# A change to a kernel

A Trainium2 kernel in Tile for eight cores. Each change is traced through the code before it is run; then its result is given, and at the end why.

## The inputs

From the reference program:

~~~python
kernel_name = 'mk_adj_preln_d4_adj_r2_6d8cc0'
~~~

The reference program's inputs, by name, type and shape, before any split over the cores:

~~~text
x: bfloat16 [64, 128, 64]
adj: bfloat16 [64, 128, 128]
L1_gnn_W1: bfloat16 [128, 192]
L1_gnn_b1: bfloat16 [192]
L1_gnn_W2: bfloat16 [192, 64]
L1_gnn_b2: bfloat16 [64]
L2_gnn_gamma: bfloat16 [64]
L2_gnn_beta: bfloat16 [64]
L2_gnn_W: bfloat16 [64, 64]
L2_gnn_b: bfloat16 [64]
L3_gnn_W: bfloat16 [64, 64]
L3_gnn_a: bfloat16 [128, 1]
~~~

## The kernel

This version passes the check below. Lines that stand in the diff are not repeated here, as marked.

~~~python
from concourse import mybir, bass
from concourse.kernels.custom_comms.mesh import tile_mesh_allgather_device
F32 = mybir.dt.float32
BF = mybir.dt.bfloat16
I32 = mybir.dt.int32
OP = mybir.AluOpType
AF = mybir.ActivationFunctionType
X = mybir.AxisListType.X
NG = 8
NP = 4
SHARD = ("core_a", "core_b", "hbm")
ALL = [list(range(8))]
CHUNKS = [
    [(0, 4, 128)],
    [(4, 4, 128)],
    [(8, 4, 128)],
    [(12, 4, 128)],
    [(16, 3, 92), (19, 4, 50)],
    [(23, 12, 16)],
]
def input_shard_spec():
    return {"x": (SHARD, None, None), "adj": (SHARD, None, None)}
def kernel(tc, ins, outs):
    nc = tc.nc
    V, S, G, T = nc.vector, nc.scalar, nc.gpsimd, nc.tensor
    goff = {}
    cw = []
    e = 0
    for ch in CHUNKS:
        c0 = e
        for (s0, ns, n) in ch:
            goff[s0] = e
            e += ns * n
        cw.append((c0, e - c0))
    E = e
    cnt = [sum(ns for ch in CHUNKS for (s0, ns, n) in ch if n > j) for j in range(128)]
    HS = [slice(0, 4), slice(4, 8)]
    with tc.tile_pool(name="c", bufs=1) as C, \
# ... lines 39 to 89 stand in the diff
        V.memset(c128[:], 128.0)
        inv128 = C.tile([128, 128], BF, name="inv128")
        V.memset(inv128[:], 1.0 / 128)
# ... lines 93 to 99 stand in the diff
        pidx = C.tile([128, 1], F32, name="pidx")
        G.iota(pidx[:], pattern=[[0, 1]], base=0, channel_multiplier=1, allow_small_or_imprecise_dtypes=True)
        iota = C.tile([128, 128], BF, name="iota")
        G.iota(iota[:], pattern=[[1, 128]], base=0, channel_multiplier=0, allow_small_or_imprecise_dtypes=True)
        niota = C.tile([128, 128], BF, name="niota")
        V.tensor_scalar(niota[:], iota[:], -1.0, None, OP.mult)
        tri = C.tile([128, 128], BF, name="tri")
        G.affine_select(out=tri[:], in_=ones[:], compare_op=OP.is_ge, fill=0.0, base=0,
                        pattern=[[1, 128]], channel_multiplier=-1)
        ncnt = C.tile([128, 128], BF, name="ncnt")
        j = 0
        while j < 128:
            k = j
            while k < 128 and cnt[k] == cnt[j]:
# ... lines 114 to 119 stand in the diff
            q = slice(64 * hh, 64 * hh + 64)
            G.tensor_copy(nwu[q, hh, :], wsum[q, 0:128])
            G.tensor_copy(nwu[q, 2, q], wsum[q, 128:192])
        b1f = C.tile([128, 2], F32, name="b1f")
        G.tensor_copy(b1f[:], cols[:, 0:2])
        nb1 = C.tile([128, 2], F32, name="nb1")
        G.tensor_scalar(nb1[:], cols[:, 0:2], -1.0, None, OP.mult)
        w2n = C.tile([128, 64], BF, name="w2n")
        G.tensor_scalar(w2n[:], w2s[:], -1.0, None, OP.mult)
        def big(name):
            return C.tile([128, NG, 128], BF, name=name)
        m, at, mt, ct, pt, pm, mtp, rt, mbias, ast, asc = [big(n) for n in
            ("m", "at", "mt", "ct", "pt", "pm", "mtp", "rt", "mbias", "ast", "asc")]
        nemp = C.tile([128, NP, 3, 128], BF, name="nemp")
        ohs = [C.tile([128, 4, E], BF, name="oh%d" % h) for h in range(2)]
        key = C.tile([128, NG], F32, name="key")
        d = C.tile([128, NG], F32, name="d")
        rdeg = C.tile([128, NG], F32, name="rdeg")
        lnd = C.tile([128, NG], F32, name="lnd")
        sd = C.tile([128, NG], F32, name="sd")
# ... lines 140 to 197 stand in the diff
            T.matmul(p[:], lhsT=ones[:], rhs=mtp[:, hs, :], start=True, stop=False)
            T.matmul(p[:], lhsT=inv128[:], rhs=ncnt[:].unsqueeze(1).to_broadcast([128, 4, 128]), start=False, stop=True)
            pv = p[:].rearrange("p (a t) k -> p a t k", t=2)
            S.activation(nemp[:, 2 * h:2 * h + 2, 0:2, :], pv, AF.Relu, scale=-1.0)
            for i in range(2):
                q = slice(64 * i, 64 * i + 64)
# ... lines 204 to 221 stand in the diff
                T.matmul(pc[:, i:i + 1], lhsT=at[:, 4 * h + i, :], rhs=ones[:, 0:1], start=True, stop=True)
# ... lines 223 to 240 stand in the diff
        S.copy(w1t[:], pw[:])
        pw = ps([128, 64])
        for hh in range(2):
            T.matmul(pw[64 * hh:64 * hh + 64, :], lhsT=w1t[:], rhs=w2s[:], start=True, stop=True)
# ... lines 245 to 256 stand in the diff
        resm = C.tile([128, 2, 128], BF, name="resm")
        KB = 16
        fmk = C.tile([128, KB * 256], BF, name="fmk")
        fnb = C.tile([128, 3, KB], BF, name="fnb")
        ft = C.tile([128, KB, 128], F32, name="ft")
        state = {}
        def setup(pr):
            gp = (2 * pr, 2 * pr + 1)
            hh = h1[pr // 2]
            l0 = (2 * pr) % 4
            pT = ps([128, 128], BF)
            T.transpose(pT[:], hh[:, l0:l0 + 2, :], ident[:])
            hT = W.tile([128, 128], BF, name="hT")
            S.copy(hT[:], pT[:])
            pX = ps([128, 128])
            for i in range(2):
                T.matmul(pX[64 * i:64 * i + 64, :], lhsT=hh[:, l0 + i, :], rhs=pm[:, gp[i], :], start=True, stop=True)
            xp = W.tile([128, 128], BF, name="xp")
            S.copy(xp[:], pX[:])
            pV = ps([128, 512])
            T.matmul(pV[:], lhsT=hT[:], rhs=wv[:], start=True, stop=True)
            nv = nva[:, pr]
            S.activation(nv.rearrange("p t h -> p (t h)"), pV[:, 0:384], AF.Copy, scale=-1.0)
            vw = W.tile([128, 2, 64], BF, name="vw")
            V.tensor_tensor(vw[:], bc[:, 0:1, :].to_broadcast([128, 2, 64]),
                            pV[:, 384:512].rearrange("p (g o) -> p g o", g=2), OP.subtract)
            pU = ps([128, 3, 128])
            for t in range(3):
                T.matmul(pU[:, t, :], lhsT=nwu[:, t, :], rhs=xp[:], start=True, stop=True)
            nu = nua[:, pr]
            S.activation(nu[:, 0:2, :], pU[:, 0:2, :], AF.Identity, bias=nb1[:, 0:1], scale=-1.0)
# ... lines 288 to 298 stand in the diff
                G.dma_start(out=dnv[:], in_=nva[:, pr])
                G.memset(acc[:], 0.0)
                for k0 in range(0, 128, KB):
                    G.dma_start(out=fmk[:], in_=dmk[k0:k0 + KB, :, :].rearrange("k g r -> (k g r)").unsqueeze(0).to_broadcast([128, KB * 256]))
                    with nc.allow_non_contiguous_dma(reason="fallback columns"):
                        for i in range(2):
                            G.dma_start(out=fnb[:, i, :], in_=dnv[k0:k0 + KB, i, 0:128].rearrange("k h -> h k"))
                            G.dma_start(out=fnb[64 * i:64 * i + 64, 2, :], in_=dnv[k0:k0 + KB, i, 128:192].rearrange("k h -> h k"))
                    fm = fmk[:].rearrange("p (k g r) -> p k g r", g=2, r=128)
                    for t in range(3):
                        ub = nua[:, pr, t, :].unsqueeze(1).to_broadcast([128, KB, 128])
                        vb = fnb[:, t, :].unsqueeze(2).to_broadcast([128, KB, 128])
                        G.tensor_tensor(ft[:], vb, ub, OP.subtract)
                        G.tensor_scalar(ft[:], ft[:], 0.0, None, OP.max)
                        if t < 2:
                            G.tensor_tensor(ft[:], ft[:], vb, OP.subtract)
                            G.tensor_tensor(ft[:], ft[:], fm[:, :, t, :], OP.mult)
                        else:
                            for i in range(2):
                                q = slice(64 * i, 64 * i + 64)
                                G.tensor_tensor(ft[q], ft[q], fm[q, :, i, :], OP.mult)
                        w = KB
                        while w > 1:
                            w //= 2
                            G.tensor_tensor(ft[:, 0:w, :], ft[:, 0:w, :], ft[:, w:2 * w, :], OP.add)
                        G.tensor_tensor(acc[:, t, :], acc[:, t, :], ft[:, 0, :], OP.add)
                G.tensor_tensor(cr[:], cr[:], acc[:], OP.add)
        def main(pr, hooks):
            gp = (2 * pr, 2 * pr + 1)
            oh = ohs[pr // 2]
            l0 = (2 * pr) % 4
            nv, nu = nva[:, pr], nua[:, pr]
            xp, vw, cr = state[pr]
            R = PR.tile([128, 4, 128], F32, tag="R", name="R")
            first = [True, True]
            def red(i, lhsT, rhs, ns, n, stop=False):
                T.matmul(R[64 * i:64 * i + 64, 0:ns, 0:n], lhsT=lhsT, rhs=rhs, start=first[i], stop=stop, skip_group_check=True)
                first[i] = False
            def blocks(ch, c0):
                for (s0, ns, n) in ch:
                    o = goff[s0] - c0
                    for b in range(0, ns, 4):
                        k = min(4, ns - b)
                        yield o + b * n, k, n
            for ci, ch in enumerate(CHUNKS):
                c0, w = cw[ci]
                pg0 = ps([128, 512])
                for i in range(2):
                    T.matmul(pg0[64 * i:64 * i + 64, 0:w], lhsT=nv[:, 0, 64 * i:64 * i + 64], rhs=oh[:, l0, c0:c0 + w], start=True, stop=True)
                pg1 = ps([128, 512])
                for i in range(2):
                    T.matmul(pg1[64 * i:64 * i + 64, 0:w], lhsT=nv[:, 1, 64 * i:64 * i + 64], rhs=oh[:, l0 + 1, c0:c0 + w], start=True, stop=True)
                pg2 = ps([128, 512])
                for i in range(2):
                    T.matmul(pg2[64 * i:64 * i + 64, 0:w], lhsT=nv[:, i, 128:192], rhs=oh[:, l0 + i, c0:c0 + w], start=True, stop=False, skip_group_check=True)
                for bi, (s0, ns, n) in enumerate(ch):
                    o = goff[s0] - c0
                    for i in range(2):
                        q = slice(64 * i, 64 * i + 64)
                        T.matmul(pg2[q, o:o + ns * n].rearrange("p (s n) -> p s n", s=ns), lhsT=nwu[:, 2, q],
                                 rhs=xp[:, 0:n].unsqueeze(1).to_broadcast([128, ns, n]), start=False, stop=True, skip_group_check=True)
                ty = TP.tile([128, 512], BF, name="ty")
                S.copy(ty[:, 0:w], pg1[:, 0:w])
                tz = TP.tile([128, 512], BF, name="tz")
                S.activation(tz[:, 0:w], pg2[:, 0:w], AF.Relu, bias=b1f[:, 1:2])
                tx = TP.tile([128, 512], BF, name="tx")
                for t, src, dst in ((0, pg0, tx), (1, ty, ty)):
                    for (s0, ns, n) in ch:
                        o = goff[s0] - c0
                        V.tensor_tensor(dst[:, o:o + ns * n].rearrange("p (s n) -> p s n", s=ns),
                                        src[:, o:o + ns * n].rearrange("p (s n) -> p s n", s=ns),
                                        nu[:, t, 0:n].unsqueeze(1).to_broadcast([128, ns, n]), OP.min)
                bl = list(blocks(ch, c0))
                v3 = lambda tl, o, k, n: tl[:, o:o + k * n].rearrange("p (s n) -> p s n", s=k)
                for (o, k, n) in bl:
                    red(0, w2n[:], v3(tx, o, k, n), k, n)
                    red(1, w2n[:], v3(ty, o, k, n), k, n)
                for (o, k, n) in bl:
                    for i in range(2):
# ... lines 378 to 389 stand in the diff
            for s in range(4):
                T.matmul(pO[:], lhsT=Rs[:, s, :], rhs=ident[:], start=(s == 0), stop=(s == 3))
            op_ = W.tile([128, 2, 64], BF, name="op")
            S.copy(op_[:], pO[:].rearrange("p (g o) -> p g o", g=2))
            pF = ps([128, 2, 64])
# ... lines 395 to 411 stand in the diff
        wl3 = C.tile([128, 2, 64], BF, name="wl3")
        s1b = C.tile([128, 2, 128], BF, name="s1b")
        s2b = C.tile([128, 2, 128], BF, name="s2b")
        wa = C.tile([128, 2], F32, name="wa")
        for t in (wl2, wl3, s1b, s2b):
            G.memset(t[:], 0.0)
        for t in range(2):
            junk = W.tile([128, 64], F32, name="junk")
            G.tensor_tensor(junk[:], wsm[:, 1, :], bc[:, 2 + t, :], OP.mult)
            V.reduce_sum(wa[:, t:t + 1], junk[:], axis=X)
        for hh in range(2):
            q = slice(64 * hh, 64 * hh + 64)
            G.tensor_copy(wl2[q, hh, :], wsm[q, 0, :])
# ... lines 425 to 456 stand in the diff
        tile_mesh_allgather_device(tc, sta[:], st[:], "R p f -> S p R f", replica_groups=ALL)
        qT = []
        for pr in range(NP):
            p = ps([128, 128])
            for i in range(2):
                q = slice(64 * i, 64 * i + 64)
                T.matmul(p[q, :], lhsT=h2[pr][:, i, :], rhs=ast[:, 2 * pr + i, :], start=True, stop=False)
                T.matmul(p[q, :], lhsT=h2[pr][:, i, :], rhs=ident[:], start=False, stop=True)
            t = W.tile([128, 128], BF, name="qT", bufs=NP)
            S.copy(t[:], p[:])
            qT.append(t)
        one1 = C.tile([1, 1], F32, name="one1")
        V.memset(one1[:], 1.0 / 8192)
        pb = ps([128, 2])
        for k in range(2):
            for r in range(8):
                for hh in range(2):
                    T.matmul(pb[64 * hh:64 * hh + 64, k:k + 1], lhsT=sta[:, r, 64 * k:64 * k + 64], rhs=one1[:],
                             start=(r == 0), stop=(r == 7), skip_group_check=True)
        bst = C.tile([128, 2], F32, name="bst")
        V.tensor_copy(bst[:], pb[:])
        msq = C.tile([128, 1], F32, name="msq")
        V.tensor_tensor(msq[:], bst[:, 0:1], bst[:, 0:1], OP.mult)
        bv = C.tile([128, 1], F32, name="bv")
        V.tensor_tensor(bv[:], bst[:, 1:2], msq[:], OP.subtract)
        br = C.tile([128, 1], F32, name="br")
        S.activation(br[:], bv[:], AF.Ln, bias=eps[:, 0:1])
        S.activation(br[:], br[:], AF.Exp, scale=-0.5)
        scl = C.tile([128, 1], F32, name="scl")
        V.tensor_tensor(scl[:], br[:], gb[:, 0:1], OP.mult)
        ms = C.tile([128, 1], F32, name="ms")
        V.tensor_tensor(ms[:], bst[:, 0:1], scl[:], OP.mult)
        sh = C.tile([128, 1], F32, name="sh")
        V.tensor_tensor(sh[:], gb[:, 1:2], ms[:], OP.subtract)
        wsc = C.tile([128, 2, 64], BF, name="wsc")
        V.tensor_scalar(wsc[:], wl2[:], scl[:, 0:1], None, OP.mult)
        shb = C.tile([128, 128], BF, name="shb")
        V.tensor_scalar(shb[0:64, :], ones[0:64, :], sh[0:64, 0:1], None, OP.mult)
        pcb = ps([128, 64])
        T.matmul(pcb[:], lhsT=shb[0:64, :], rhs=wsm[0:64, 0, :], start=True, stop=True)
        cb = C.tile([128, 64], BF, name="cb")
        V.tensor_tensor(cb[:], pcb[:], bc[:, 1, :], OP.add)
        x3 = C.tile([128, NG, 64], F32, name="x3")
        xo = C.tile([128, NG, 64], BF, name="xo")
        for pr in range(NP):
            gs = slice(2 * pr, 2 * pr + 2)
            p = ps([128, 2, 64])
            T.matmul(p[:], lhsT=qT[pr][:], rhs=wsc[:], start=True, stop=False, skip_group_check=True)
            for i in range(2):
                T.matmul(p[:, i, :], lhsT=ast[:, 2 * pr + i, :], rhs=cb[:], start=False, stop=False, skip_group_check=True)
                T.matmul(p[:, i, :], lhsT=ident[:], rhs=cb[:], start=False, stop=True, skip_group_check=True)
            lr = W.tile([128, 2, 64], F32, name="lr")
            S.activation(lr[:], p[:], AF.Relu, scale=0.99)
            V.scalar_tensor_tensor(lr[:], p[:], 0.01, lr[:], OP.mult, OP.add)
            V.tensor_tensor(x3[:, gs, :], lr[:], x2[:, gs, :], OP.add)
            h3 = ln(x3, gs, "3")
            pT = ps([128, 128], BF)
            T.transpose(pT[:], h3[:], ident[:])
            hT = W.tile([128, 128], BF, name="hT3")
            S.copy(hT[:], pT[:])
            pW = ps([128, 2, 64])
            T.matmul(pW[:], lhsT=hT[:], rhs=wl3[:], start=True, stop=True)
            wh = W.tile([128, 2, 64], BF, name="wh")
            S.copy(wh[:], pW[:])
            pZ = ps([128, 2, 128])
            T.matmul(pZ[:], lhsT=hT[:], rhs=s1b[:], start=True, stop=False, skip_group_check=True)
            for i in range(2):
                T.matmul(pZ[:, i, :], lhsT=s2b[:, i, :], rhs=hT[:], start=False, stop=False, skip_group_check=True)
            T.matmul(pZ[:], lhsT=ident[:], rhs=mbias[:, gs, :], start=False, stop=True, skip_group_check=True)
            mx = W.tile([128, 2], F32, name="mx")
            V.tensor_reduce(mx[:], pZ[:], axis=X, op=OP.max)
            nmx = W.tile([128, 2], F32, name="nmx")
            m2 = W.tile([128, 2], F32, name="m2")
            V.tensor_scalar(m2[:], mx[:], 0.2, None, OP.mult)
            V.tensor_tensor(nmx[:], m2[:], mx[:], OP.max)
            V.tensor_scalar(nmx[:], nmx[:], -1.0, None, OP.mult)
            lz = W.tile([128, 2, 128], F32, name="lz")
            S.activation(lz[:], pZ[:], AF.Relu, scale=0.8)
            V.scalar_tensor_tensor(lz[:], pZ[:], 0.2, lz[:], OP.mult, OP.add)
            pe = W.tile([128, 2, 128], BF, name="pe")
            rs = W.tile([128, 2], F32, name="rs")
            for i in range(2):
                S.activation(pe[:, i, :], lz[:, i, :], AF.Exp, bias=nmx[:, i:i + 1], accum_out=rs[:, i:i + 1])
            pP = ps([128, 2, 128], BF)
            for i in range(2):
                T.transpose(pP[:, i, :], pe[:, i, :], ident[:])
            pT_ = W.tile([128, 2, 128], BF, name="pTs")
            V.tensor_copy(pT_[:], pP[:])
            pY = ps([128, 2, 64])
            for i in range(2):
                T.matmul(pY[:, i, :], lhsT=pT_[:, i, :], rhs=wh[:, i, :], start=True, stop=True)
            ri = W.tile([128, 2], F32, name="ri")
            V.reciprocal(ri[:], rs[:])
            y = W.tile([128, 2, 64], F32, name="y")
            V.tensor_tensor(y[:], pY[:], ri[:].unsqueeze(2).to_broadcast([128, 2, 64]), OP.mult)
            ymin = W.tile([128, 2, 64], F32, name="ymin")
            V.tensor_scalar(ymin[:], y[:], 0.0, None, OP.min)
            ey = W.tile([128, 2, 64], F32, name="ey")
            S.activation(ey[:], ymin[:], AF.Exp)
            V.tensor_scalar(y[:], y[:], 0.0, -1.0, OP.max, OP.add)
            V.tensor_tensor(y[:], y[:], x3[:, gs, :], OP.add)
            V.tensor_tensor(xo[:, gs, :], y[:], ey[:], OP.add)
        every = C.tile([128, 8, NG * 64], BF, name="every")
        tile_mesh_allgather_device(tc, every[:], xo[:].rearrange("p g f -> p (g f)"), "R p f -> S p R f", replica_groups=ALL)
        out = outs[0]
        for r in range(0, 8, 4):
            eng = nc.sync if r == 0 else nc.scalar
            eng.dma_start(out=out[8 * r:8 * r + 32, :, :].rearrange("g j f -> j g f"),
                          in_=every[:, r:r + 4, :].rearrange("p r (g f) -> p (r g) f", g=NG))
~~~

## The check

Each version is built for the chip and then run in the instruction-level simulator with its race detector on. The run must end, and the outputs must be finite and agree with the reference within bounds. A version can fail by a data race, a semaphore race, a deadlock, NaN or inf, wrong values, a read of memory that it has not written, or a refusal by the build. The simulator fills memory that was never written with NaN and refuses most reads of bytes that still belong to an earlier tile. Tile gives a tile its slot at its first write; tiles of one tag take their slots in the order in which the code first writes them, while other ready work may be reordered; a deadlock over slots is found when the kernel is built. The race detector takes semaphore waits and drains, with what follows from them, as order. Queue order serves between TensorE's matmuls and transposes, except in the row-tile case below; on another engine it does not order a compute instruction's write after an earlier compute instruction's read, whatever the distance. It also counts as data races, when nothing orders them, two engines on one PSUM bank and 32-partition quadrant, reads included; two matmuls from different row tiles of one tiling mode into one bank and quadrant; and two Pool instructions in which different Q7 cores both read or both write the same 16 partitions, the cores being counted from each operand's start partition. A wait on an engine's compute instruction covers its earlier compute instructions. Most reads of SBUF or PSUM bytes last written under another tensor's name are refused, padding included.

## Change 1, to the kernel above

~~~diff
--- before.py
+++ after.py
@@ -39,51 +39,11 @@
             tc.tile_pool(name="w", bufs=2) as W, \
             tc.tile_pool(name="tp", bufs=4) as TP, \
             tc.tile_pool(name="dr", bufs=1, space=bass.MemoryType.DRAM) as DR, \
-            tc.psum_pool(name="ps", bufs=5) as PS, \
-            tc.psum_pool(name="st", bufs=1) as PST, \
+            tc.psum_pool(name="ps", bufs=6) as PS, \
             tc.psum_pool(name="pr", bufs=2) as PR:
         def ps(shape, dt=F32, tag="G"):
             return PS.tile(shape, dt, tag=tag, name="ps")
         S.preload_act_table_set("natural_log_exp_and_others")
-        wv = C.tile([128, 512], BF, name="wv")
-        V.memset(wv[:], 0.0)
-        a_sb = C.tile([128, NG, 128], BF, name="a_sb")
-        x0 = C.tile([128, NG, 64], BF, name="x0")
-        adj, xin = ins["adj"], ins["x"]
-        for h in range(2):
-            g = slice(4 * h, 4 * h + 4)
-            nc.sync.dma_start(out=a_sb[:, g, :], in_=adj[g, :, :].rearrange("g j k -> j g k"))
-        nc.scalar.dma_start(out=x0[:], in_=xin[:, :, :].rearrange("g j f -> j g f"))
-        w1d = ins["L1_gnn_W1"][:, :].rearrange("(t f) h -> f t h", t=2)
-        w1s = C.tile([128, 2, 192], BF, name="w1s")
-        nc.scalar.dma_start(out=w1s[0:64], in_=w1d)
-        nc.scalar.dma_start(out=w1s[64:128], in_=w1d)
-        for hh in range(2):
-            nc.sync.dma_start(out=wv[64 * hh:64 * hh + 64, 192 * hh:192 * hh + 192], in_=w1d[:, 1, :])
-        cols = C.tile([128, 4], BF, name="cols")
-        b1 = ins["L1_gnn_b1"]
-        col = lambda ap: ap.rearrange("(p o) -> p o", o=1)
-        w2s = C.tile([128, 64], BF, name="w2s")
-        w2c = C.tile([128, 2, 64], BF, name="w2c")
-        V.memset(w2c[:], 0.0)
-        bc = C.tile([128, 4, 64], BF, name="bc")
-        wsm = C.tile([128, 2, 64], BF, name="wsm")
-        with nc.allow_non_contiguous_dma(reason="parameter columns"):
-            nc.sync.dma_start(out=cols[:, 0:1], in_=col(b1[0:128]))
-            for hh in range(2):
-                nc.sync.dma_start(out=cols[64 * hh:64 * hh + 64, 1:2], in_=col(b1[128:192]))
-            nc.sync.dma_start(out=w2s[:], in_=ins["L1_gnn_W2"][0:128, :])
-            for hh in range(2):
-                nc.sync.dma_start(out=w2c[64 * hh:64 * hh + 64, hh, :], in_=ins["L1_gnn_W2"][128:192, :])
-            nc.sync.dma_start(out=bc[:, 0, :], in_=ins["L1_gnn_b2"][:].unsqueeze(0).to_broadcast([128, 64]))
-            nc.sync.dma_start(out=bc[:, 1, :], in_=ins["L2_gnn_b"][:].unsqueeze(0).to_broadcast([128, 64]))
-            nc.sync.dma_start(out=bc[:, 2:4, :], in_=ins["L3_gnn_a"][:, :].rearrange("(t f) o -> o t f", t=2).to_broadcast([128, 2, 64]))
-            for hh in range(2):
-                q = slice(64 * hh, 64 * hh + 64)
-                nc.sync.dma_start(out=cols[q, 2:3], in_=col(ins["L2_gnn_gamma"][:]))
-                nc.sync.dma_start(out=cols[q, 3:4], in_=col(ins["L2_gnn_beta"][:]))
-                nc.sync.dma_start(out=wsm[q, 0, :], in_=ins["L2_gnn_W"][:, :])
-                nc.sync.dma_start(out=wsm[q, 1, :], in_=ins["L3_gnn_W"][:, :])
         ones = C.tile([128, 128], BF, name="ones")
         V.memset(ones[:], 1.0)
         c128 = C.tile([128, 128], BF, name="c128")
@@ -93,7 +53,6 @@
         eps = C.tile([128, 1], F32, name="eps")
         V.memset(eps[:], 1e-5)
         nwu = C.tile([128, 3, 128], BF, name="nwu")
-        V.memset(nwu[:], 0.0)
         ident = C.tile([128, 128], BF, name="ident")
         G.affine_select(out=ident[:], in_=ones[:], compare_op=OP.is_equal, fill=0.0, base=0,
                         pattern=[[-1, 128]], channel_multiplier=1)
@@ -114,6 +73,45 @@
                 k += 1
             V.memset(ncnt[:, j:k], -float(cnt[j]))
             j = k
+        wv = C.tile([128, 512], BF, name="wv")
+        V.memset(wv[:], 0.0)
+        a_sb = C.tile([128, NG, 128], BF, name="a_sb")
+        x0 = C.tile([128, NG, 64], BF, name="x0")
+        adj, xin = ins["adj"], ins["x"]
+        nc.sync.dma_start(out=a_sb[:, 0:4, :], in_=adj[0:4, :, :].rearrange("g j k -> j g k"))
+        nc.sync.dma_start(out=x0[:], in_=xin[:, :, :].rearrange("g j f -> j g f"))
+        nc.sync.dma_start(out=a_sb[:, 4:8, :], in_=adj[4:8, :, :].rearrange("g j k -> j g k"))
+        w1d = ins["L1_gnn_W1"][:, :].rearrange("(t f) h -> f t h", t=2)
+        w1s = C.tile([128, 2, 192], BF, name="w1s")
+        nc.scalar.dma_start(out=w1s[0:64], in_=w1d)
+        nc.scalar.dma_start(out=w1s[64:128], in_=w1d)
+        for hh in range(2):
+            nc.sync.dma_start(out=wv[64 * hh:64 * hh + 64, 192 * hh:192 * hh + 192], in_=w1d[:, 1, :])
+        cols = C.tile([128, 4], BF, name="cols")
+        b1 = ins["L1_gnn_b1"]
+        col = lambda ap: ap.rearrange("(p o) -> p o", o=1)
+        w2s = C.tile([128, 64], BF, name="w2s")
+        w2c = C.tile([128, 2, 64], BF, name="w2c")
+        V.memset(w2c[:], 0.0)
+        V.memset(nwu[:], 0.0)
+        bc = C.tile([128, 4, 64], BF, name="bc")
+        wsm = C.tile([128, 2, 64], BF, name="wsm")
+        with nc.allow_non_contiguous_dma(reason="parameter columns"):
+            nc.sync.dma_start(out=cols[:, 0:1], in_=col(b1[0:128]))
+            for hh in range(2):
+                nc.sync.dma_start(out=cols[64 * hh:64 * hh + 64, 1:2], in_=col(b1[128:192]))
+            nc.sync.dma_start(out=w2s[:], in_=ins["L1_gnn_W2"][0:128, :])
+            for hh in range(2):
+                nc.sync.dma_start(out=w2c[64 * hh:64 * hh + 64, hh, :], in_=ins["L1_gnn_W2"][128:192, :])
+            nc.sync.dma_start(out=bc[:, 0, :], in_=ins["L1_gnn_b2"][:].unsqueeze(0).to_broadcast([128, 64]))
+            nc.sync.dma_start(out=bc[:, 1, :], in_=ins["L2_gnn_b"][:].unsqueeze(0).to_broadcast([128, 64]))
+            nc.sync.dma_start(out=bc[:, 2:4, :], in_=ins["L3_gnn_a"][:, :].rearrange("(t f) o -> o t f", t=2).to_broadcast([128, 2, 64]))
+            for hh in range(2):
+                q = slice(64 * hh, 64 * hh + 64)
+                nc.sync.dma_start(out=cols[q, 2:3], in_=col(ins["L2_gnn_gamma"][:]))
+                nc.sync.dma_start(out=cols[q, 3:4], in_=col(ins["L2_gnn_beta"][:]))
+                nc.sync.dma_start(out=wsm[q, 0, :], in_=ins["L2_gnn_W"][:, :])
+                nc.sync.dma_start(out=wsm[q, 1, :], in_=ins["L3_gnn_W"][:, :])
         wsum = C.tile([128, 192], BF, name="wsum")
         G.tensor_tensor(wsum[:], w1s[:, 0, :], w1s[:, 1, :], OP.add)
         for hh in range(2):
@@ -140,58 +138,70 @@
         nrd = C.tile([128, NG], F32, name="nrd")
         viol = C.tile([128, 2], F32, name="viol")
         x1 = C.tile([128, NG, 64], F32, name="x1")
-        def ln(xt, gs, name):
+        def ln_stages(xt, gs, name, res):
             n = gs.stop - gs.start
             s = W.tile([128, n], F32, tag="ln_s%d" % n, name="ln_s")
-            V.reduce_sum(s[:], xt[:, gs, :], axis=X)
             nm = W.tile([128, n], F32, tag="ln_m%d" % n, name="ln_m")
-            V.tensor_scalar(nm[:], s[:], -1.0 / 64, None, OP.mult)
             xc = W.tile([128, n, 64], F32, tag="ln_xc%d" % n, name="ln_xc")
-            V.tensor_tensor(xc[:], xt[:, gs, :], nm[:].unsqueeze(2).to_broadcast([128, n, 64]), OP.add)
             sq = W.tile([128, n, 64], F32, tag="ln_sq%d" % n, name="ln_sq")
-            S.activation(sq[:], xc[:], AF.Square, scale=0.125)
             v = W.tile([128, n], F32, tag="ln_v%d" % n, name="ln_v")
-            V.reduce_sum(v[:], sq[:], axis=X)
             r = W.tile([128, n], F32, tag="ln_r%d" % n, name="ln_r")
-            S.activation(r[:], v[:], AF.Ln, bias=eps[:, 0:1])
-            S.activation(r[:], r[:], AF.Exp, scale=-0.5)
             h = W.tile([128, n, 64], BF, tag="ln_h" + name, name="ln_h", bufs=NG // n)
-            V.scalar_tensor_tensor(h[:], xc[:], 0.0, r[:].unsqueeze(2).to_broadcast([128, n, 64]), OP.max, OP.mult)
-            return h
+            res.append(h)
+            def a():
+                V.reduce_sum(s[:], xt[:, gs, :], axis=X)
+                V.tensor_scalar(nm[:], s[:], -1.0 / 64, None, OP.mult)
+                V.tensor_tensor(xc[:], xt[:, gs, :], nm[:].unsqueeze(2).to_broadcast([128, n, 64]), OP.add)
+                S.activation(sq[:], xc[:], AF.Square, scale=0.125)
+            def b():
+                V.reduce_sum(v[:], sq[:], axis=X)
+                S.activation(r[:], v[:], AF.Ln, bias=eps[:, 0:1])
+                S.activation(r[:], r[:], AF.Exp, scale=-0.5)
+            def c():
+                V.scalar_tensor_tensor(h[:], xc[:], 0.0, r[:].unsqueeze(2).to_broadcast([128, n, 64]), OP.max, OP.mult)
+            return a, b, c
+        def ln(xt, gs, name):
+            res = []
+            for f in ln_stages(xt, gs, name, res):
+                f()
+            return res[0]
+        h0 = [None, None]
         h1 = [None, None]
-        pA = []
-        for h in range(2):
+        pk = [None, None]
+        def s_tr(h):
             p = ps([128, 4, 128], BF)
             for i in range(4):
                 T.transpose(p[:, i, :], a_sb[:, 4 * h + i, :], ident[:])
-            pA.append(p)
-        def struct_a(h):
-            hs = HS[h]
-            V.tensor_scalar(mt[:, hs, :], pA[h][:], 0.0, None, OP.is_gt)
-            S.copy(at[:, hs, :], pA[h][:])
+            V.tensor_scalar(mt[:, HS[h], :], p[:], 0.0, None, OP.is_gt)
+            S.copy(at[:, HS[h], :], p[:])
+        def s_m(h):
+            V.tensor_scalar(m[:, HS[h], :], a_sb[:, HS[h], :], 0.0, None, OP.is_gt)
+        def s_pre(h):
+            pk[h] = ps([128, 4, 128])
+            T.matmul(pk[h][:], lhsT=inv128[:], rhs=niota[:].unsqueeze(1).to_broadcast([128, 4, 128]), start=True, stop=False)
+        def s_key(h):
             pc = ps([128, 2, 4])
             for i in range(4):
                 T.matmul(pc[:, 0, i:i + 1], lhsT=mt[:, 4 * h + i, :], rhs=c128[:, 0:1], start=True, stop=True)
-            V.tensor_scalar(key[:, hs], pc[:, 0, :], pidx[:, 0:1], None, OP.subtract)
-            p = ps([128, 4, 128])
-            T.matmul(p[:], lhsT=c128[:], rhs=mt[:, hs, :], start=True, stop=False)
-            T.matmul(p[:], lhsT=inv128[:], rhs=niota[:].unsqueeze(1).to_broadcast([128, 4, 128]), start=False, stop=True)
-            V.tensor_tensor(ct[:, hs, :], p[:], key[:, hs].unsqueeze(2).to_broadcast([128, 4, 128]), OP.is_lt)
+            T.matmul(pk[h][:], lhsT=c128[:], rhs=mt[:, HS[h], :], start=False, stop=True)
+            V.tensor_scalar(key[:, HS[h]], pc[:, 0, :], pidx[:, 0:1], None, OP.subtract)
+        def s_ct(h):
+            V.tensor_tensor(ct[:, HS[h], :], pk[h][:], key[:, HS[h]].unsqueeze(2).to_broadcast([128, 4, 128]), OP.is_lt)
+        def s_pm(h):
             pc2 = ps([128, 4])
             for i in range(4):
                 T.matmul(pc2[:, i:i + 1], lhsT=ct[:, 4 * h + i, :], rhs=ones[:, 0:1], start=True, stop=True)
-            V.tensor_tensor(pm[:, hs, :], iota[:].unsqueeze(1).to_broadcast([128, 4, 128]),
+            V.tensor_tensor(pm[:, HS[h], :], iota[:].unsqueeze(1).to_broadcast([128, 4, 128]),
                             pc2[:].unsqueeze(2).to_broadcast([128, 4, 128]), OP.is_equal)
-        def struct_b(h):
-            hs = HS[h]
-            V.tensor_scalar(m[:, hs, :], a_sb[:, hs, :], 0.0, None, OP.is_gt)
+        def s_mtp(h):
             p = ps([128, 4, 128])
             for i in range(4):
                 T.matmul(p[:, i, :], lhsT=m[:, 4 * h + i, :], rhs=pm[:, 4 * h + i, :], start=True, stop=True)
-            S.copy(mtp[:, hs, :], p[:])
+            S.copy(mtp[:, HS[h], :], p[:])
+        def s_rt(h):
             p = ps([128, 4, 128])
-            T.matmul(p[:], lhsT=tri[:], rhs=mtp[:, hs, :], start=True, stop=True)
-            V.tensor_tensor(rt[:, hs, :], p[:], mtp[:, hs, :], OP.mult)
+            T.matmul(p[:], lhsT=tri[:], rhs=mtp[:, HS[h], :], start=True, stop=True)
+            V.tensor_tensor(rt[:, HS[h], :], p[:], mtp[:, HS[h], :], OP.mult)
         def struct_c(h):
             hs = HS[h]
             p = ps([128, 4, 128])
@@ -204,18 +214,19 @@
                 S.activation(nemp[q, 2 * h:2 * h + 2, 2, :], pv[q, :, i, :], AF.Relu, scale=-1.0)
             junk = W.tile([1, 512], BF, name="junkv")
             S.activation(junk[:], p[0:1].rearrange("p a k -> p (a k)"), AF.Relu, accum_out=viol[0:1, h:h + 1])
+            G.tensor_copy(rsum[0:1, h:h + 1], viol[0:1, h:h + 1])
             p = ps([128, 4, 128], BF)
             for i in range(4):
                 T.transpose(p[:, i, :], pm[:, 4 * h + i, :], ident[:])
             S.copy(pt[:, hs, :], p[:])
-        def onehot(h, lo, hi):
+        def onehot(h, lo, hi, eng=None):
             for ch in CHUNKS:
                 for (s0, ns, n) in ch:
                     for i in range(ns):
                         if lo <= s0 + i < hi:
                             o = goff[s0] + i * n
-                            V.tensor_scalar(ohs[h][:, :, o:o + n], rt[:, HS[h], 0:n], float(s0 + i + 1), None, OP.is_equal)
-        def lay0(h):
+                            (eng or V).tensor_scalar(ohs[h][:, :, o:o + n], rt[:, HS[h], 0:n], float(s0 + i + 1), None, OP.is_equal)
+        def degrees(h):
             hs = HS[h]
             pc = ps([128, 4])
             for i in range(4):
@@ -223,18 +234,38 @@
             V.tensor_copy(d[:, hs], pc[:])
             V.tensor_scalar(rdeg[:, hs], d[:, hs], 1.0, None, OP.max)
             V.reciprocal(rdeg[:, hs], rdeg[:, hs])
+        def lay0(h):
+            hs = HS[h]
             p = ps([128, 4, 64])
             for i in range(4):
                 T.matmul(p[:, i, :], lhsT=at[:, 4 * h + i, :], rhs=h0[h][:, i, :], start=True, stop=True)
             V.tensor_tensor(x1[:, hs, :], p[:], rdeg[:, hs].unsqueeze(2).to_broadcast([128, 4, 64]), OP.mult)
             V.tensor_tensor(x1[:, hs, :], x1[:, hs, :], x0[:, hs, :], OP.add)
-        h0 = [None, None]
-        struct_a(0)
-        h0[0] = ln(x0, HS[0], "0")
-        struct_b(0)
-        lay0(0)
-        h1[0] = ln(x1, HS[0], "1")
-        onehot(0, 0, 8)
+        EN = mybir.EngineType
+        with tc.manual_schedule(engines={EN.DVE, EN.Activation, EN.PE}):
+            s_pre(0)
+            s_tr(0)
+            r0, r1 = [], []
+            la, lb, lc = ln_stages(x0, HS[0], "0", r0)
+            la()
+            s_m(0)
+            s_key(0)
+            s_ct(0)
+            lb()
+            s_pm(0)
+            lc()
+            h0[0] = r0[0]
+            degrees(0)
+            s_mtp(0)
+            lay0(0)
+            la, lb, lc = ln_stages(x1, HS[0], "1", r1)
+            la()
+            s_rt(0)
+            lb()
+            onehot(0, 0, 4)
+            lc()
+            h1[0] = r1[0]
+            onehot(0, 4, 10)
         pw = ps([128, 64], BF)
         T.transpose(pw[:], w1s[0:64, 1, 0:128], ident[0:64, 0:64])
         w1t = C.tile([128, 64], BF, name="w1t")
@@ -245,12 +276,10 @@
         for hh in range(2):
             q = slice(64 * hh, 64 * hh + 64)
             S.copy(wv[q, 384 + 64 * hh:448 + 64 * hh], pw[q, :])
-        struct_c(0)
-        onehot(0, 8, 35)
         x2 = C.tile([128, NG, 64], F32, name="x2")
         nva = C.tile([128, NP, 2, 192], BF, name="nva")
         nua = C.tile([128, NP, 3, 128], BF, name="nua")
-        rsum = C.tile([128, 1], I32, name="rsum")
+        rsum = C.tile([128, 2], I32, name="rsum")
         dmk = DR.tile([128, 2, 128], BF, name="dmk")
         dnv = DR.tile([128, 2, 192], BF, name="dnv")
         acc = C.tile([128, 3, 128], F32, name="acc")
@@ -288,11 +317,10 @@
             S.activation(nu[:, 2, :], pU[:, 2, :], AF.Identity, bias=nb1[:, 1:2], scale=-1.0)
             cr = W.tile([128, 3, 128], BF, name="cr")
             V.scalar_tensor_tensor(cr[:], nu, 0.0, nemp[:, pr], OP.min, OP.mult)
-            fallback(pr, cr)
             state[pr] = (xp, vw, cr)
         def fallback(pr, cr):
             gs = slice(2 * pr, 2 * pr + 2)
-            with tc.If(rv > 0):
+            with tc.If(rvs[pr // 2] > 0):
                 G.tensor_tensor(resm[:], rt[:, gs, :], ncnt[:].unsqueeze(1).to_broadcast([128, 2, 128]), OP.add)
                 G.tensor_scalar(resm[:], resm[:], 0.0, None, OP.is_gt)
                 G.dma_start(out=dmk[:], in_=resm[:])
@@ -378,12 +406,20 @@
                         red(i, w2c[:, i, :], v3(tz, o, k, n), k, n)
                 if ci in hooks:
                     hooks[ci]()
+            fallback(pr, cr)
             for i in range(2):
                 red(i, vw[:, i, :], mtp[:, gp[i], :].unsqueeze(1), 1, 128)
             for i in range(2):
                 red(i, w2s[:], cr[:, i, :].unsqueeze(1), 1, 128)
             for i in range(2):
                 red(i, w2c[:, i, :], cr[:, 2, :].unsqueeze(1), 1, 128, stop=True)
+            state[pr] = R
+        h2 = [None] * NP
+        hst = C.tile([128, NG, 64], BF, name="hst")
+        def finish(pr):
+            R = state[pr]
+            gp = (2 * pr, 2 * pr + 1)
+            gs = slice(2 * pr, 2 * pr + 2)
             Rs = W.tile([128, 4, 128], BF, name="Rs")
             S.copy(Rs[:], R[:])
             pO = ps([128, 128])
@@ -395,17 +431,36 @@
             for i in range(2):
                 T.matmul(pF[:, i, :], lhsT=pt[:, gp[i], :], rhs=op_[:, i, :], start=True, stop=True)
             V.tensor_tensor(x2[:, 2 * pr:2 * pr + 2, :], pF[:], x1[:, 2 * pr:2 * pr + 2, :], OP.add)
-        h0[1] = ln(x0, HS[1], "0")
-        struct_a(1)
-        struct_b(1)
-        struct_c(1)
-        V.tensor_tensor(rsum[0:1, :], viol[0:1, 0:1], viol[0:1, 1:2], OP.add)
-        rv = G.value_load(rsum[0:1, 0:1], min_val=0, max_val=65536)
+            h2[pr] = ln(x2, gs, "2")
+            S.square(hst[:, gs, :], h2[pr][:])
+        rvs = [None, None]
+        def second_half_a():
+            h0[1] = ln(x0, HS[1], "0")
+            s_pre(1)
+            s_tr(1)
+            s_m(1)
+            s_key(1)
+            s_ct(1)
+            s_pm(1)
+            degrees(1)
+            s_mtp(1)
+        def second_half_b():
+            lay0(1)
+            h1[1] = ln(x1, HS[1], "1")
+            s_rt(1)
+        def c0():
+            struct_c(0)
+            rvs[0] = G.value_load(rsum[0:1, 0:1], min_val=0, max_val=65536)
+        def c1():
+            struct_c(1)
+            rvs[1] = G.value_load(rsum[0:1, 1:2], min_val=0, max_val=65536)
+        def h00():
+            onehot(0, 10, 35)
+            c0()
         setup(0)
-        lay0(1)
-        h1[1] = ln(x1, HS[1], "1")
-        main(0, {2: lambda: setup(1), 1: lambda: onehot(1, 0, 8)})
-        main(1, {1: lambda: onehot(1, 8, 35), 2: lambda: setup(2)})
+        main(0, {0: h00, 1: second_half_a, 2: lambda: setup(1), 3: second_half_b})
+        onehot(1, 14, 35, G)
+        main(1, {0: lambda: finish(0), 1: lambda: onehot(1, 0, 14), 2: c1, 3: lambda: setup(2)})
         gb = C.tile([128, 2], F32, name="gb")
         G.tensor_copy(gb[:], cols[:, 2:4])
         wl2 = C.tile([128, 2, 64], BF, name="wl2")
@@ -425,32 +480,27 @@
             G.tensor_copy(wl3[q, hh, :], wsm[q, 1, :])
             G.tensor_scalar(s1b[q, hh, :], ones[q, :], wa[q, 0:1], None, OP.mult)
             G.tensor_scalar(s2b[q, hh, :], ones[q, :], wa[q, 1:2], None, OP.mult)
+        G.tensor_scalar(mbias[:], m[:], 1.0, 9e15, OP.subtract, OP.mult)
         S.activation(lnd[:], d[:], AF.Ln)
         S.activation(sd[:], lnd[:], AF.Exp, scale=0.5)
         S.activation(nrd[:], lnd[:], AF.Exp, scale=-0.5)
         V.tensor_scalar(nrd[:], nrd[:], -1.0, None, OP.mult)
-        main(2, {2: lambda: setup(3)})
-        main(3, {})
-        G.tensor_scalar(mbias[:], m[:], 1.0, 9e15, OP.subtract, OP.mult)
         G.tensor_tensor(asc[:], a_sb[:], sd[:].unsqueeze(2).to_broadcast([128, NG, 128]), OP.mult)
-        for h in HS:
-            p = ps([128, 4, 128], BF)
-            for i in range(4):
-                T.transpose(p[:, i, :], asc[:, h.start + i, :], ident[:])
-            for i in range(4):
-                g = h.start + i
-                S.activation(ast[:, g, :], p[:, i, :], AF.Copy, scale=nrd[:, g:g + 1])
-        hst = C.tile([128, NG, 2, 64], BF, name="hst")
-        h2 = [None] * NP
+        def ast_prep():
+            for h in range(2):
+                p = ps([128, 4, 128], BF)
+                for i in range(4):
+                    T.transpose(p[:, i, :], asc[:, 4 * h + i, :], ident[:])
+                V.tensor_tensor(ast[:, HS[h], :], p[:], nrd[:, HS[h]].unsqueeze(2).to_broadcast([128, 4, 128]), OP.mult)
+        main(2, {0: lambda: finish(1), 1: ast_prep, 2: lambda: setup(3)})
+        main(3, {0: lambda: finish(2)})
+        finish(3)
         pst = PR.tile([1, 128], F32, tag="R", name="pst")
         for pr in range(NP):
-            gs = slice(2 * pr, 2 * pr + 2)
-            h2[pr] = ln(x2, gs, "2")
-            G.tensor_copy(hst[:, gs, 0, :], h2[pr][:])
-            S.square(hst[:, gs, 1, :], h2[pr][:])
             for i in range(2):
                 g = 2 * pr + i
-                T.matmul(pst[:], lhsT=ones[:, 0:1], rhs=hst[:, g, :, :], start=(g == 0), stop=(g == NG - 1))
+                T.matmul(pst[:, 0:64], lhsT=ones[:, 0:1], rhs=h2[pr][:, i, :], start=(g == 0), stop=(g == NG - 1), skip_group_check=True)
+                T.matmul(pst[:, 64:128], lhsT=ones[:, 0:1], rhs=hst[:, g, :], start=False, stop=(g == NG - 1), skip_group_check=True)
         st = C.tile([1, 128], F32, name="st")
         S.copy(st[:], pst[:])
         sta = C.tile([1, 8, 128], F32, name="sta")
~~~

### Trace

1. The diff, hunk by hunk.
 - Pools: `ps` goes from 5 to 6 bufs, pool `st` (1) goes, `pr` stays at 2. The loads of `wv`, `a_sb`, `x0`, `w1s` and the parameters move below the constants, as does `V.memset(nwu[:], 0.0)`. `x0` changes its issuing engine.
 - `ln` is split into `ln_stages` with parts a, b, c. `struct_a` and `struct_b` become `s_tr`, `s_m`, `s_pre`, `s_key`, `s_ct`, `s_pm`, `s_mtp`, `s_rt`, with `pk[h]` held in PSUM.
 - `struct_c` gains a copy to `rsum[0:1, h:h+1]`. `onehot` takes an engine. `lay0` loses its degree part to `degrees`.
 - The first half runs under `tc.manual_schedule`. The direct calls `struct_c(0)` and `onehot(0, 8, 35)` go.
 - `rsum` becomes [128, 2]. `fallback` moves from `setup` to `main` and tests `rvs[pr // 2]`.
 - `main` ends with `state[pr] = R`, and the tail becomes `finish(pr)`, with `ln(x2)` and the square into `hst`.
 - The second half moves into hooks of `main(0)` and `main(1)`, `struct_c(0)` with it through `h00` and `c0`.
 - `mbias` and `ast` are prepared earlier, the latter on VectorE. `hst` shrinks to [128, 8, 64], and `pst` is summed by two matmuls per g.

2. PSUM space. The `G` tag takes 6 banks and `R` takes 2, which is 8 of 8. The largest `G` tile, [128, 4, 128] fp32, is 2048 bytes per partition, one bank. The total fits exactly.

3. Moved loads. Does anything read `wv`, `w1s`, `cols` or `nwu` before the new place? The lines between are memsets, iota, `affine_select`, `niota` and `ncnt`, and none names them. `wsum` follows the loads. `V.memset(nwu[:], 0.0)` precedes the `G.tensor_copy(nwu[q, hh, :], ...)` lines. Closed.

4. `pk[0]`. `s_pre(0)` writes with `start=True, stop=False`, and `s_key(0)` adds `c128` times `mt` with `start=False, stop=True`. Between them `s_tr` takes another `G` slot and `pc` a third, so no bank is shared and no `first_mm` clears another group's bits. `s_ct` reads `pk[0]` afterwards. In the manual region the matmul order s_pre, s_tr, s_key has each VectorE input produced by an earlier line, so a cycle is not visible.

5. `ln_stages` in that region. `ln_s4` and its siblings are first written in `la` of "0", then in `la` of "1", and each has 2 bufs. `h` is appended to `res` before `c` runs, but `h0[0] = r0[0]` is assigned after `lc()`, and `lay0(0)` comes later. Closed.

6. `R` slots. `main(0)` takes slot 0 and `main(1)` takes slot 1. `finish(0)` in hook 0 of `main(1)` copies out slot 0, so `main(2)` can write it. `finish(1)` in hook 0 of `main(2)` frees slot 1 for `main(3)`. `finish(2)` in `main(3)` frees slot 0 for `pst`. `state[pr]` is a triple when `main` unpacks it and R only at the end. No cycle over slots.

7. One-hot columns. `main(0)` chunk 0 uses slots 0 to 3, chunk 1 slots 4 to 7, chunk 2 slots 8 to 11. `onehot(0, 0, 10)` is done before it, and `h00` in hook 0 fills 10 to 34 before chunk 2 is written. For half 1, `onehot(1, 14, 35, G)` and `onehot(1, 0, 14)` both precede `main(2)`, and `rt[:, 4:8]` comes from `second_half_b`. Both inputs are SBUF, so GpSimd may run it.

8. Registers. `rvs[0]` is set in `c0`, hook 0 of `main(0)`, and `fallback(0)` reads it after the chunk loop. `rvs[1]` is set in `c1`, hook 2 of `main(1)`, and its first reader is `fallback(2)` in `main(2)`. `rsum[0:1, h]` is copied by GpSimd from SBUF `viol` ahead of each load. Closed.

9. `nemp`. Who writes it before its first read? The only writes are in `struct_c(h)`: `S.activation(nemp[:, 2 * h:2 * h + 2, 0:2, :], pv, ...)` and `S.activation(nemp[q, 2 * h:2 * h + 2, 2, :], ...)`. For pairs 0 and 1, h = 0. The old text called `struct_c(0)` directly after the `wv` copies, ahead of `setup(0)`. The new text calls it only in `c0`, from `h00`, as `main(0, {0: h00, ...})`.

10. Readers of `nemp`. `setup(pr)` has `V.scalar_tensor_tensor(cr[:], nu, 0.0, nemp[:, pr], OP.min, OP.mult)`. By the call order: `setup(0)` is on the line before `main(0, ...)`. Pair 0 therefore reads `nemp[:, 0]`, 3 × 128 bf16 per partition, before any instruction has written `nemp`. `setup(1)` runs in hook 2 of `main(0)`, after hook 0, so pair 1 is fine. `setup(2)` runs in hook 3 of `main(1)`, after `c1` in hook 2, and `setup(3)` later, so these are fine too.

11. Can a reordering save pair 0? Dependencies are taken from the order in which the instructions are traced, so the read of `nemp[:, 0]` comes before the write in `struct_c(0)`, and that write is a write after a read. No memset of `nemp` is printed, and its creation is a bare `C.tile`. The tile has not even received a first write when `setup(0)` is traced. The read finds unwritten bytes on every schedule.

12. Remaining places, briefly. `pt` is written by `struct_c` and read only in `finish`, which comes later. For `pst`, the g = 0 matmul on columns 0:64 starts and clears the whole bank's bits on that quadrant (the Trainium skill's PSUM page), so columns 64:128 with `start=False` overwrite first and accumulate after. `ast_prep` reads PSUM on VectorE with one PSUM input and writes SBUF, which is legal.

13. Weighing. Space, `R` slots, `pk`, one-hot columns and registers close. The fault in steps 9 to 11 is certain: pair 0's `cr` multiplies by never-written `nemp`. The forecast is a refused read of unwritten memory; NaN in an output would be only its later trace.

Verdict before the run: it reads memory that it has not written, or goes out of bounds (chance of passing: 4 in 100).

### Result

The version read memory that it had not written, or went out of bounds.

~~~text
concourse.bass_interp.WorkerFailure: Worker process crashed during simulation: 1 (exit code 1), 2 (exit code 1), 3 (exit code 1), 4 (exit code 1), 5 (exit code 1), 6 (exit code 1), 7 (exit code 1), 8 (exit code 1)
Worker 1 raised RuntimeError: Attempt to read data for sbuf tensor nemp_195 (id: 41) accessed memory that's uninitialized
(The other workers' errors are in this exception's `raised`, and on stderr.)
~~~

## Trying a fix

Steps 9 to 11 found this fault: `nemp_195` is the tile `nemp`, read as `nemp[:, 0]` by `setup(0)` ahead of `struct_c(0)`. A repair has to trace `c0()` before `setup(0)`; the later pairs already have their writer first, so only this call moves.

~~~diff
--- before.py
+++ after.py
@@ -457,5 +457,5 @@
         def h00():
             onehot(0, 10, 35)
-            c0()
+        c0()
         setup(0)
         main(0, {0: h00, 1: second_half_a, 2: lambda: setup(1), 3: second_half_b})
~~~

`c0()` now writes `nemp` for pairs 0 and 1 before `setup(0)` reads it. Its inputs `mtp[:, 0:4]`, `pm[:, 0:4]` and `ncnt` are complete, and `rsum` exists. Its two `G` tiles are evacuated at once, so 6 + 2 banks still suffice. `rvs[0]` is set earlier than its reader needs. What remains is a fault that the first one hid, in the manual schedule or the moved fallback; none is visible. Chance of passing: 85 in 100.

The patched version passed the check.

The pass confirms that with `c0()` ahead of `setup(0)` the read of `nemp[:, 0]` finds written bytes; the patched version was not run on a chip. The patch cures the fault. It gives up having `struct_c(0)` and the load of `rvs[0]` in hook 0 of `main(0)`; `onehot(0, 10, 35)` stays there. Another place is to form `cr` in `main`, after the chunk loop and ahead of `fallback(pr, cr)`. So the sentence before the patch, that a repair has to trace `c0()` before `setup(0)`, is too strong: what has to come later than the write is the read of `nemp`.

## Why change 1 failed

The rule that decides the case, that most reads of memory never written are refused, this one of `nemp` among them, comes from the check's description and the message. Tile takes dependencies from program order, so a write traced later waits behind the read instead of feeding it. Before the change, the direct call `struct_c(0)` stood ahead of `setup(0)` and protected the read.

A chip would be harmed too, by the code's order: `cr` for pair 0 would be formed from whatever bytes the buffer held and go through `red` into `R`, hence into the outputs, which would be right only by chance. Not run on a chip.

The trace in hindsight. The forecast was right, and steps 9 to 11 decided it. Step 5 is false in one detail: `ln_s4`, `ln_m4`, `ln_xc4` and `ln_sq4` are first written in `la`, while `ln_v4` and `ln_r4` are first written in `lb` and the `ln_h` tiles in `lc`. The three parts of "0" all come before those of "1", so its conclusion stands. Step 3's "none names them" is also false in one detail: the line `nwu = C.tile([128, 3, 128], BF, name="nwu")` stays among the constants, but it only creates the tile and reads nothing.

Step 7's "Both inputs" is inexact: the `tensor_scalar` of `onehot` has one tensor input, `rt`, and its output is in `ohs`, both in SBUF, so GpSimd may still run it.

The message does not name the reading instruction. The `cr` line of `setup` is the only printed reader of `nemp`, and `setup(0)` is its only call ahead of the `struct_c` that writes its pair; the patched version, which moves only the call of `c0()`, bears this out.

Step 4's "a cycle is not visible" rested on inspection alone; the simulation started, so the build found no deadlock in the failing version. The pass of the patched version shows that the first fault hid no second one that the check finds.

To carry over. When a producer call is moved into a hook or callback, list every reader of the buffers it writes and check that the bytes each one reads are written earlier in program order, by that call or by another. Include the setup call just before the hooked loop.
